# A change to a kernel

A Trainium2 kernel in raw Bass. Each change is traced through the code before it is run; then its result is given, and at the end why.

## The inputs

From the reference program:

~~~python
kernel_name = 'mk_seq_postln_d4_jaxref_r8_d5fde8'
~~~

The reference program's inputs, by name, type and shape:

~~~text
L0_attn_x: float32 [16, 256, 128]
L0_attn_w_down_q: float32 [64, 128]
L0_attn_w_down_kv: float32 [64, 128]
L0_attn_w_up_q: float32 [1024, 64]
L0_attn_w_up_k: float32 [1024, 64]
L0_attn_w_up_v: float32 [1024, 64]
L0_attn_w_out: float32 [128, 1024]
L0_attn_ln_scale: float32 [128]
L0_attn_ln_bias: float32 [128]
L0_ffn_norm_scale: float32 [128]
L0_ffn_w_router: float32 [8, 128]
L0_ffn_w_up: float32 [8, 512, 128]
L0_ffn_w_down: float32 [8, 128, 256]
L1_attn_Wq: float32 [128, 128]
L1_attn_bq: float32 [128]
L1_attn_Wk: float32 [128, 128]
L1_attn_bk: float32 [128]
L1_attn_Wv: float32 [128, 128]
L1_attn_bv: float32 [128]
L1_attn_Wo: float32 [128, 128]
L1_attn_bo: float32 [128]
L1_ffn_centroids: float32 [8, 128]
L1_ffn_routing_bias: float32 [8]
L1_ffn_Wfc_r: float32 [8, 512, 128]
L1_ffn_Wproj_r: float32 [8, 128, 512]
L1_ffn_Wfc_sh: float32 [2, 512, 128]
L1_ffn_Wproj_sh: float32 [2, 128, 512]
L2_attn_Wq: float32 [128, 128]
L2_attn_Wk: float32 [128, 128]
L2_attn_Wv: float32 [128, 128]
L2_attn_Wo: float32 [128, 128]
L2_attn_Wg: float32 [16, 128]
L2_attn_bg: float32 [16]
L2_ffn_router_w: float32 [128, 8]
L2_ffn_router_b: float32 [8]
L2_ffn_w1: float32 [8, 128, 128]
L2_ffn_b1: float32 [8, 128]
L2_ffn_w2: float32 [8, 128, 128]
L2_ffn_b2: float32 [8, 128]
L3_attn_Wq: float32 [128, 128]
L3_attn_bq: float32 [128]
L3_attn_Wk: float32 [128, 128]
L3_attn_bk: float32 [128]
L3_attn_Wv: float32 [128, 128]
L3_attn_bv: float32 [128]
L3_attn_Wa: float32 [16, 128]
L3_attn_ba: float32 [16]
L3_attn_Wb: float32 [16, 128]
L3_attn_bb: float32 [16]
L3_attn_conv_q: float32 [128, 1, 4]
L3_attn_conv_k: float32 [128, 1, 4]
L3_attn_conv_v: float32 [128, 1, 4]
L3_attn_Wo: float32 [128, 128]
L3_attn_bo: float32 [128]
L3_ffn_gate_W: float32 [128, 8]
L3_ffn_W1: float32 [8, 128, 64]
L3_ffn_b1: float32 [8, 64]
L3_ffn_W2: float32 [8, 64, 128]
L3_ffn_b2: float32 [8, 128]
L3_ffn_Ws1: float32 [128, 64]
L3_ffn_bs1: float32 [64]
L3_ffn_Ws2: float32 [64, 128]
L3_ffn_bs2: float32 [128]
L3_ffn_route_scale: float32 []
~~~

## The kernel

This version passes the check below. Parts that the changes do not touch are left out, as marked.

~~~python
from contextlib import ExitStack
import concourse.bass as bass
from concourse import mybir
from concourse.alu_op_type import AluOpType as ALU
F32 = mybir.dt.float32
F16 = mybir.dt.float16
U32 = mybir.dt.uint32
ACT = mybir.ActivationFunctionType
AX_X = mybir.AxisListType.X
P = 128
D = 128
SEQS, SEQ = 16, 256
TOK = SEQS * SEQ
BLK = 512
TPB = BLK // P
NBLK = TOK // BLK
SPB = BLK // SEQ
E = 8
HEADS0, DH0, RANK0 = 16, 64, 64
PAIRS = HEADS0 // 2
UNITS = PAIRS * 2 * SPB
DH = 8
CH0 = 4
CH1 = 4
NSH = 2
CAP = max(int(TOK * 1.25 / E), 4)
STEPS = 8
CPT = 2
TURNS = SEQ // (STEPS * CPT)
NSTEP = STEPS * CPT
LN_EPS = 1e-5
SWAPS = (0,1)
FILL = (0,2,2,2)
NORM_FILL = (28,34,22,20,22,20)
XT_FILL = 4
FILL_2 = (14,)
RMS_EPS = 1e-6
L2_EPS = 1e-6
NEG = -1.0e30
# ... lines 40 to 42 left out
    def __init__(self, sem, per=1):
        self.sem, self.per = sem, per
    def at(self, turn, n=0):
        return turn * self.per + (n + 1)
class Steps:
    def __init__(self, eng, sem, turn, per):
        self.eng, self.sem, self.turn, self.per, self.n = eng, sem, turn, per, 0
    def do(self, instruction):
        instruction.then_inc(self.sem, 1)
        self.n += 1
    def sync(self):
        self.eng.wait_ge(self.sem, self.turn * self.per + self.n)
    def end(self):
        assert self.n == self.per, (self.n, self.per)
def build(nc, t, out):
    with ExitStack() as ctx:
        def sb(name, shape, dt=F32):
            return ctx.enter_context(nc.sbuf_tensor(name, shape, dt))
        def sem(name):
            return ctx.enter_context(nc.semaphore(name))
        ident = sb("ident", [P, P])
        rope_sin = sb("rope_sin", [P, SEQ])
        head_ones = sb("head_ones", [P, P])
# ... lines 66 to 77 left out
        def parts(o, e, c):
            both = big0[:, o:o + e * c * P].bitcast(F16)
            return [both[:, n * e * c * P:(n + 1) * e * c * P].rearrange("p (e c m) -> p e c m", e=e, c=c)
                    for n in range(2)]
# ... lines 82 to 106 left out
        b1_2 = sb("b1_2", [P, E])
        b2_2 = sb("b2_2", [E, P])
        w3a = sb("w3a", [P, 3, P])
        wab3 = sb("wab3", [P, 2, P])
# ... lines 111 to 118 left out
        ws2_3 = sb("ws2_3", [64, P])
        sel_e = sb("sel_e", [P, DH, P])
        LNS, LNB, RMSW, BQ1, BK1, BV1, BG2, BQ3, BK3, BV3, BA3, BB3, BO3, BS3, RS3 = range(15)
        def col(n):
            return cols[:, n:n + 1]
# ... lines 124 to 153 left out
        wts = sb("wts", [P, 2, TPB])
        gates = sb("gates", [P, TPB, E])
        wides = [sb(f"wide{n}", [P, 2 * BLK]) for n in range(8)]
        room = [wides[n // 2][:, (n % 2) * BLK:(n % 2 + 1) * BLK] for n in range(16)]
# ... lines 158 to 161 left out
        ps = [ctx.enter_context(nc.psum_tensor(f"ps{n}", [P, BLK], F32)) for n in range(8)]
        def tiles(ap):
            return ap.rearrange("p (t m) -> p t m", t=TPB)
        def halves(ap):
            return ap.rearrange("p (s q) -> p s q", s=2)
# ... lines 167 to 176 left out
        class Norms:
            def __init__(self, tag, calls, turned):
                self.var = Count(sem(tag + "_var"), calls)
                self.rstd = Count(sem(tag + "_rstd"), calls)
                self.x = Count(sem(tag + "_x"), calls * TPB)
                self.tr = Count(sem(tag + "_tr"), turned)
                self.xt = Count(sem(tag + "_xt"), turned)
        def norm_stats(dve, st, nm, i, c, src):
            for k in range(TPB):
                st.do(dve.bn_stats(stats[:, k, :], src[:, k, :]))
            st.sync()
            st.do(dve.memset(gate_scratch[:, :], 0.0))
            for k in range(TPB):
                last = dve.bn_aggr(mv[:, k, :], stats[:, k, :])
                if k < TPB - 1:
                    st.do(last)
                else:
                    last.then_inc(nm.var.sem, 1)
        def rms_stats(dve, st, nm, i, c, src, sq):
            for k in range(TPB):
                last = dve.tensor_tensor_reduce(out=sq[:, k, :], in0=src[:, k, :], in1=src[:, k, :],
                                                scale=1.0 / D, scalar=0.0, op0=ALU.mult, op1=ALU.add,
                                                accum_out=mv[:, k, 1:2])
                if k < TPB - 1:
                    st.do(last)
                else:
                    last.then_inc(nm.var.sem, 1)
        def norm_rstd(pool, st, nm, i, c, eps):
            pool.wait_ge(nm.var.sem, nm.var.at(i, c))
            st.do(pool.tensor_tensor(vare[:, :], mv[:, :, 1], eps[:, :], ALU.add))
            st.sync()
            pool.tensor_tensor(rstd[:, :], vare[:, :], mhalf[:, 0:TPB], ALU.pow).then_inc(nm.rstd.sem, 1)
        def norm_apply(dve, st, nm, i, c, src, dst, centre=True):
            dve.wait_ge(nm.var.sem, nm.var.at(i, c))
            dve.wait_ge(nm.rstd.sem, nm.rstd.at(i, c))
            for k in range(TPB):
                if centre:
                    last = dve.tensor_scalar(dst[:, k, :], src[:, k, :], mv[:, k, 0:1], rstd[:, k:k + 1],
                                             ALU.subtract, ALU.mult)
                else:
                    last = dve.tensor_scalar(dst[:, k, :], src[:, k, :], rstd[:, k:k + 1], None, ALU.mult)
                last.then_inc(nm.x.sem, 1)
            dve.wait_ge(nm.x.sem, nm.x.at(i, TPB * c + TPB - 1))
        def norm_transpose(pe, nm, i, c, r, src, bank):
            if nm is n1:
                keep_warm(pe, bank, NORM_FILL[r])
            for k in range(TPB):
                pe.wait_ge(nm.x.sem, nm.x.at(i, TPB * c + k))
                last = pe.transpose(bank[:, k * P:(k + 1) * P], src[:, k, :], ident[:, :])
            last.then_inc(nm.tr.sem, 1)
            if nm is n1:
                keep_warm(pe, ps[7], XT_FILL)
        def load_table(act, n, function):
            act.activation(table_scratch[:, n:n + 1], ones[:, :], function)
        def norm_copy(act, nm, i, r, dst, bank, scale=None, bias=None):
            act.wait_ge(nm.tr.sem, nm.tr.at(i, r))
            if scale is None:
                last = act.activation(dst[:, :], bank[:, :], ACT.Copy)
            else:
                last = act.activation(dst[:, :], bank[:, :], ACT.Identity, scale=scale,
                                      bias=0.0 if bias is None else bias)
            last.then_inc(nm.xt.sem, 1)
        def raw_parts():
            flat = lambda v: v.rearrange("p e c m -> p (e c m)")
            yield w_up[0], up0_raw, flat(up0[0]), flat(up0[1])
            for raws, arrived, w in ((up1_raw, w_up[1:], up1), (dn1_raw, w_dn[1:], dn1)):
                for n, raw in enumerate(raws):
                    two_e = slice(2 * n, 2 * n + 2)
                    yield arrived[n], raw[:, :], flat(w[0][:, two_e]), flat(w[1][:, two_e])
            yield w_dn[0], dn0_raw, flat(dn0[0]), flat(dn0[1])
        RAWS = 2 + 2 * (NE1 // 2)
        def hidden_parts(n):
            both = room[n].bitcast(F16)
            return both[:, 0:BLK], both[:, BLK:2 * BLK]
        def split_down(pe, bank, n, w, first, last_chunk, high, low):
            h_h, h_l = hidden_parts(n)
            pe.wait_ge(*high)
            for k in range(TPB):
                for m in range(2):
                    pe.matmul(bank[:, k * P:(k + 1) * P], h_h[:, k * P:(k + 1) * P], w[m],
                              start=(first and k == 0 and m == 0), stop=False, skip_group_check=True)
            pe.wait_ge(*low)
            for k in range(TPB):
                last = pe.matmul(bank[:, k * P:(k + 1) * P], h_l[:, k * P:(k + 1) * P], w[0],
                                 start=False, stop=last_chunk, skip_group_check=True)
            return last
        def low_1_done(i, n):
            if n < CH1:
                return h1_first.sem, h1_first.at(i, n)
            return h1_l[n % 2].sem, h1_l[n % 2].at(i, (n - CH1) // 2)
        def low_1(eng, i, x, odd):
            for n in range(CH1 * x + odd, CH1 * (x + 1), 2) if x else range(CH1):
                eng.wait_ge(h1.sem, h1.at(i, n))
                high, low = hidden_parts(n % (2 * CH1))
                if n < CH1 * x + 2 and x >= 2:
                    eng.wait_ge(dn1_mm.sem, dn1_mm.at(i, x - 2))
                eng.tensor_tensor(low, room[8 + n % 4][:, :], high, ALU.subtract).then_inc(low_1_done(i, n)[0], 1)
        def high_x(act, i, c):
            act.wait_ge(n1.xt.sem, n1.xt.at(i, 1 if c == 0 else 3))
            act.activation(x_h[:, :], x_t[:, :], ACT.Copy).then_inc(xh.sem, 1)
        def low_x(dve, i, c):
            dve.wait_ge(xh.sem, xh.at(i, c))
            dve.tensor_tensor(x_l[:, :], x_t[:, :], x_h[:, :], ALU.subtract).then_inc(xl.sem, 1)
        def split_mm(pe, bank, w, e, c, i, call, first):
            if first:
                pe.wait_ge(xh.sem, xh.at(i, call))
            pe.matmul(bank[:, :], w[0][:, e, c, :], x_h[:, :], start=True, stop=False)
            pe.matmul(bank[:, :], w[1][:, e, c, :], x_h[:, :], start=False, stop=False)
            if first:
                pe.wait_ge(xl.sem, xl.at(i, call))
            return pe.matmul(bank[:, :], w[0][:, e, c, :], x_l[:, :], start=False, stop=True)
        def keep_warm(pe, bank, count):
            for _ in range(count):
                pe.matmul(bank[:, :], up0[0][:, 0, 0, :], up0[0][:, 0, :, :], start=True, stop=True)
        def router_mm(pe, src_t, w, bank, done):
            for k in range(TPB):
                last = pe.matmul(bank[:, k * E:(k + 1) * E], src_t[:, k * P:(k + 1) * P], w[:, :],
                                 start=True, stop=True)
            last.then_inc(done.sem, 1)
        def top_two(dve, st, src):
            st.sync()
            st.do(dve.memset(gate_scratch[:, :], 0.0))
            for k in range(TPB):
                st.do(dve.max(top8[:, k, :], src[:, k, :]))
            st.sync()
            st.do(dve.memset(gate_scratch[:, :], 0.0))
            for k in range(TPB):
                st.do(dve.max_index(top8i[:, k, :], top8[:, k, :], src[:, k, :]))
            st.sync()
            st.do(dve.tensor_copy(top8f[:, :, :], top8i[:, :, 0:2]))
            st.sync()
            for n in range(2):
                st.do(dve.tensor_tensor(oh[:, n, :, :], iota8[:, :].unsqueeze(1).to_broadcast([P, TPB, E]),
                                        top8f[:, :, n:n + 1].to_broadcast([P, TPB, E]), ALU.is_equal))
        def pick_two(dve, st, src):
            st.sync()
            for n in range(2):
                st.do(dve.tensor_tensor(ohs[:, n, :, :], oh[:, n, :, :], src[:, :, :], ALU.mult))
            st.sync()
            st.do(dve.tensor_reduce(two[:, :, :].rearrange("p n t -> p (n t)"),
                                    ohs[:, :, :, :].rearrange("p n t e -> p (n t) e"), AX_X, ALU.add))
        def soft_two(dve, st, first, second, done):
            st.sync()
            dve.tensor_tensor(dif[:, :], first, second, ALU.subtract).then_inc(done.sem, 1)
        def soft_act(act, i, dif_done, done):
            act.wait_ge(dif_done.sem, dif_done.at(i))
            act.activation(wts[:, 0, :], dif[:, :], ACT.Sigmoid)
            act.activation(wts[:, 1, :], dif[:, :], ACT.Sigmoid, scale=-1.0).then_inc(done.sem, 1)
        def soft_in(dve, st, first, second, done):
            st.sync()
            dve.tensor_tensor(dif[:, :], second, first, ALU.subtract).then_inc(done.sem, 1)
        def soft_pool(pool, i, dif_done, done):
            pool.wait_ge(dif_done.sem, dif_done.at(i))
            pool.tensor_tensor(wts[:, 1, :], euler[:, 0:TPB], dif[:, :], ALU.pow).then_inc(done.sem, 1)
        def soft_out(dve, st, i, done):
            dve.wait_ge(done.sem, done.at(i))
            st.do(dve.tensor_scalar(dif[:, :], wts[:, 1, :], 1.0, None, ALU.add))
            st.sync()
            st.do(dve.reciprocal(wts[:, 0, :], dif[:, :]))
            st.sync()
            st.do(dve.tensor_tensor(wts[:, 1, :], wts[:, 1, :], wts[:, 0, :], ALU.mult))
            st.sync()
        def gate_sum(dve, st, dst):
            for n in range(2):
                st.do(dve.tensor_tensor(ohs[:, n, :, :], oh[:, n, :, :],
                                        wts[:, n, :].unsqueeze(2).to_broadcast([P, TPB, E]), ALU.mult))
            st.sync()
            st.do(dve.tensor_tensor(dst, ohs[:, 0, :, :], ohs[:, 1, :, :], ALU.add))
        def gated_add(dve, st, y, gate, src, dst):
            st.sync()
            for k in range(TPB):
                last = dve.scalar_tensor_tensor(out=dst[:, k, :], in0=y[:, k * P:(k + 1) * P],
                                                scalar=gate[:, k, :], in1=src[:, k, :],
                                                op0=ALU.mult, op1=ALU.add)
                if k < TPB - 1:
                    st.do(last)
            return last
# ... lines 354 to 414 left out
        rinv = sb("rinv", [P, 4, 2])
        n2 = Norms("n2", 1, 1)
        fix_mm, fixed, s2_done = sem("fix_mm"), sem("fixed"), sem("s2_done")
        taken2 = Count(sem("taken2"))
        gt2_mm, gt2, bias2_mm = Count(sem("gt2_mm")), Count(sem("gt2")), Count(sem("bias2_mm"))
        xm2 = Count(sem("xm2"), E)
        xm2_mm = Count(sem("xm2_mm"), E)
# ... lines 422 to 450 left out
        vstep2, vstep4 = sem("vstep2"), sem("vstep4")
# ... lines 452 to 455 left out
        load2_b = sb("load2_b", [P, 2, E])
        gt = sb("gt", [E + 1, BLK])
        ss = sb("ss", [P, 8])
        nr = sb("nr", [P, 8])
# ... lines 460 to 462 left out
        HS = SEQS // 2
# ... lines 464 to 468 left out
        def wide(n):
            return wides[n][:, :].rearrange("p (t b e) -> p t b e", t=STEPS, b=SEQS)
        block = ctx.enter_context(nc.Block())
        @block.sync
        def _(sp):
            xv = t["x"].rearrange("b s d -> (b s) d").rearrange("(k p) d -> p k d", p=P)
            sp.dma_start(x_in[:, :, :], xv[:, 0:TPB, :]).then_inc(loaded_x.sem, 16)
            for name, dst in (("ident", ident[:, :]), ("cols", cols[:, :]), ("rope_cos", rope_cos[:, :]),
                              ("rope_sin", rope_sin[:, :]), ("iota8", iota8[:, :]), ("wd0", wd0[:, :]),
                              ("wup0", wup0[:, :]), ("wv0", room[0][:, 0:PAIRS * RANK0]),
# ... lines 479 to 490 left out
            for name, dst in (("up2", up2[:, :, :]), ("dn2", dn2[:, :, :]), ("b1_2", b1_2[:, :]),
                              ("b2_2", b2_2[:, :]), ("w3a", w3a[:, :, :]), ("wab3", wab3[:, :, :]),
                              ("conv3", conv3[:, :, :]), ("wo3", wo3[:, :, :]), ("wr3", wr3[:, :]),
                              ("up3", up3[:, :, :]), ("dn3", dn3[:, :, :]), ("b1_3", b1_3[:, :]),
                              ("b2_3", b2_3[:, :]), ("ws1_3", ws1_3[:, :]), ("ws2_3", ws2_3[:, :]),
                              ("sel_e", sel_e[:, :, :]), ("sel_pair", sel_pair[:, :, :])):
                sp.dma_start(dst, t[name]).then_inc(w_late, 16)
            with sp.Fori(0, NBLK - 1) as i:
# ... lines 499 to 506 left out
        def _(pool):
# ... lines 508 to 511 left out
            for w in range(3):
                pool.memset(padded[w][:, :, :], 0.0).then_inc(consts, 1)
            pool.memset(gt[:, :], 1.0).then_inc(consts, 1)
            pool.memset(load2[:, :, :], 0.0).then_inc(consts, 1)
            pool.wait_ge(consts, 12)
# ... lines 517 to 560 left out
            with pool.Fori(0, NBLK) as i:
                st = Steps(pool, pstep2, i, PPER2)
                pool.wait_ge(taken2.sem, taken2.at(i))
                for e in range(E):
                    if e >= 2:
                        pool.wait_ge(xm2_mm.sem, xm2_mm.at(i, e - 2))
                    pool.tensor_tensor(tiles(room[e % 2][:, :]), x_tok[:, :, :],
                                       gates[:, :, e:e + 1].to_broadcast([P, TPB, P]),
                                       ALU.mult).then_inc(xm2.sem, 1)
                norm_rstd(pool, st, n2, i, 0, eps_ln)
                pool.wait_ge(csl.sem, csl.at(i, 2))
                pool.wait_ge(pre3.sem, pre3.at(i, 4))
# ... lines 573 to 579 left out
            def per_seq(n, t, g):
                v = hist[n].rearrange("p (b t) -> p b t", b=SEQS)[:, g * HS:(g + 1) * HS, bass.ds(t, 1)]
                return v.to_broadcast([P, HS, DH])
            def read_out(i, n):
                h, k = n // STEPS, n % STEPS
                for g in range(2):
                    last = pool.tensor_tensor(wide(4 + h)[:, k, g * HS:(g + 1) * HS, :],
                                              st3[g][(n + 1) % 2][:, :, 0:DH],
                                              per_seq(0, i * NSTEP + n, g), ALU.mult)
                last.then_inc(read.sem, 1)
            def delta_pool(i):
                for n in range(NSTEP):
                    for g in range(2):
                        pool.wait_ge(state[g].sem, i * NSTEP + (n + 1))
                        pool.tensor_tensor(decayed[g][:, :, :], st3[g][n % 2][:, :, 0:DH],
                                           per_seq(3, i * NSTEP + n, g), ALU.mult).then_inc(decay[g].sem, 1)
                    if n >= 1:
                        read_out(i, n - 1)
                for g in range(2):
                    pool.wait_ge(state[g].sem, i * NSTEP + (NSTEP + 1))
                read_out(i, NSTEP - 1)
# ... lines 601 to 609 left out
        def _(act):
            act.wait_ge(w_small, 16 * 22)
            act.wait_ge(consts, 12)
            act.wait_ge(vo_mm, 1)
            act.activation(vo0[:, 0:4, :].rearrange("p a m -> p (a m)"), ps[0][:, :], ACT.Copy).then_inc(vo_done, 1)
            act.activation(vo0[:, 4:8, :].rearrange("p a m -> p (a m)"), ps[1][:, :], ACT.Copy).then_inc(vo_done, 1)
            for arrived, raw, high, low in raw_parts():
                act.wait_ge(arrived, 16)
                act.activation(high, raw, ACT.Copy).then_inc(high_done, 1)
            act.wait_ge(split_done, RAWS)
            with act.Fori(0, NBLK) as i:
                load_table(act, 0, ACT.Exp)
                norm_copy(act, n1, i, 0, h_t, ps[6], scale=col(LNS), bias=col(LNB))
                act.wait_ge(c_mm.sem, c_mm.at(i))
                act.activation(c_t[:, :], ps[7][:, :], ACT.Copy)
                act.activation(ck[:, 0:TPB * RANK0], ps[5][:, 0:TPB * RANK0], ACT.Copy).then_inc(c_cp.sem, 1)
                def copy_qk(p, w):
                    n = 2 * p + w
                    act.wait_ge(qk_mm.sem, qk_mm.at(i, n))
                    if n >= 2:
                        act.wait_ge(qk_rot.sem, qk_rot.at(i, n - 2))
                        act.wait_ge(qk_cos.sem, qk_cos.at(i, n - 2))
                    act.activation(qa[w][:, :], ps[w][:, :], ACT.Copy).then_inc(qk_cp.sem, 1)
                copy_qk(0, 0)
                copy_qk(0, 1)
                for n in range(UNITS + 6):
                    if n >= 4 and (n - 4) % 4 == 3 and n - 4 < UNITS:
                        p = (n - 4) // 4
                        act.wait_ge(pv_mm.sem, pv_mm.at(i, n - 4))
                        if p >= 1:
                            act.wait_ge(y0_mm.sem, y0_mm.at(i, p - 1))
                        act.activation(ovs[:, :], ps[6][:, :], ACT.Copy).then_inc(ov_cp.sem, 1)
                    if n < UNITS:
                        act.wait_ge(sc_max.sem, sc_max.at(i, n))
# ... lines 644 to 653 left out
                    if 0 <= n - 2 < UNITS:
                        m = n - 2
                        act.wait_ge(pt_mm.sem, pt_mm.at(i, m))
                        if m >= 2:
                            act.wait_ge(pv_mm.sem, pv_mm.at(i, m - 2))
                        act.activation(pts[m % 2][:, :], ps[4 + m % 2][:, :], ACT.Copy).then_inc(pt_cp.sem, 1)
                load_table(act, 1, ACT.Silu)
                norm_copy(act, n1, i, 1, x_t, ps[6], scale=col(RMSW))
                high_x(act, i, 0)
                for n in range(2 * E + 1):
# ... lines 664 to 669 left out
                    if n >= 1:
# ... lines 671 to 673 left out
                            act.wait_ge(dn0_mm.sem, dn0_mm.at(i, m // 2 - 2))
                        act.activation(hidden_parts(2 + m % 4)[0], room[8 + m % 4][:, :],
                                       ACT.Copy).then_inc(h0_h.sem, 1)
                load_table(act, 2, ACT.Exp)
                norm_copy(act, n1, i, 2, x_t, ps[6])
                for w, b in enumerate((BQ1, BK1)):
                    act.wait_ge(qkv1_mm.sem, qkv1_mm.at(i, w))
                    act.activation(room[w][:, :], ps[w][:, :], ACT.Square, bias=col(b)).then_inc(qkv1_sq.sem, 1)
                act.wait_ge(qkv1_sq.sem, qkv1_sq.at(i, 1))
                for w in range(2):
                    act.activation(room[2 + w][:, :], room[w][:, :], ACT.Exp, scale=-0.5).then_inc(qkv1_f.sem, 1)
                act.wait_ge(qkv1_mm.sem, qkv1_mm.at(i, 2))
                act.activation(room[4][:, :], ps[2][:, :], ACT.Identity, bias=col(BV1)).then_inc(qkv1_f.sem, 1)
                load_table(act, 3, ACT.Sigmoid)
                norm_copy(act, n1, i, 3, x_t, ps[6])
                high_x(act, i, 1)
                act.wait_ge(rt1.sem, rt1.at(i))
                act.activation(score_r[:, :, :], score_r[:, :, :], ACT.Sigmoid)
                act.activation(score[:, :, :], score[:, :, :], ACT.Sigmoid).then_inc(rsig1.sem, 1)
                def gelu_1(x):
                    for n in range(CH1 * x, CH1 * (x + 1)):
                        act.wait_ge(up1_mm.sem, up1_mm.at(i, n))
                        if x >= 2 and n % CH1 == 0:
                            act.wait_ge(dn1_mm.sem, dn1_mm.at(i, x - 2))
                        if n >= 4:
                            act.wait_ge(*low_1_done(i, n - 4))
                        act.activation(room[8 + n % 4][:, :], ps[n % 4][:, :], ACT.Gelu)
                        act.activation(hidden_parts(n % (2 * CH1))[0], ps[n % 4][:, :],
                                       ACT.Gelu).then_inc(h1.sem, 1)
                for x in range(NE1):
                    gelu_1(x)
                load_table(act, 4, ACT.Exp)
                norm_copy(act, n1, i, 4, x_t, ps[6])
                for w in range(2):
                    act.wait_ge(qk2_mm.sem, qk2_mm.at(i, w))
                    act.activation(room[3 + w][:, :], ps[w][:, :], ACT.Copy,
                                   scale=(float(DH) ** -0.5 if w == 0 else 1.0)).then_inc(qk2_cp.sem, 1)
                for w in range(2):
                    act.wait_ge(qk2_min.sem, qk2_min.at(i, w))
                    act.activation(room[5 + w][:, :], room[1 + w][:, :], ACT.Exp).then_inc(qk2_exp.sem, 1)
                act.wait_ge(qk2_mm.sem, qk2_mm.at(i, 2))
                act.activation(room[0][:, :], ps[2][:, :], ACT.Sigmoid, bias=col(BG2)).then_inc(qk2_cp.sem, 1)
                norm_copy(act, n1, i, 5, x_t, ps[6])
                soft_act(act, i, d2, s2)
            act.wait_ge(w_late, 16 * 17)
            with act.Fori(0, NBLK) as i:
                act.wait_ge(gt2_mm.sem, gt2_mm.at(i))
                act.activation(gt[0:E, :], ps[4][0:E, :], ACT.Copy).then_inc(gt2.sem, 1)
                for e in range(E):
                    act.wait_ge(xm2_mm.sem, xm2_mm.at(i, e))
                    if e >= 2:
                        act.wait_ge(up2_mm.sem, up2_mm.at(i, e - 2))
                    act.activation(room[2 + e % 2][:, :], ps[6 + e % 2][:, :], ACT.Copy).then_inc(xm2_cp.sem, 1)
                    act.wait_ge(up2_mm.sem, up2_mm.at(i, e))
                    if e >= 2:
                        act.wait_ge(dn2_mm.sem, dn2_mm.at(i, e - 2))
                    act.activation(room[4 + e % 2][:, :], ps[e % 2][:, :], ACT.Gelu,
                                   bias=b1_2[:, e:e + 1]).then_inc(h2.sem, 1)
                load_table(act, 5, ACT.Silu)
                norm_copy(act, n2, i, 0, x_t, ps[6])
                for w, b in enumerate((BQ3, BK3, BV3)):
                    act.wait_ge(pre3_mm.sem, pre3_mm.at(i, w))
                    act.activation(padded[w][:, :, 2:2 + SEQ], halves(ps[w][:, :]), ACT.Silu,
                                   bias=col(b)).then_inc(pre3.sem, 1)
                for w in range(3):
                    act.wait_ge(conv.sem, conv.at(i, w))
                    act.activation(room[3 + w][:, :], room[6 + w][:, :], ACT.Silu).then_inc(csl.sem, 1)
                act.wait_ge(csl.sem, csl.at(i, 2))
                act.activation(room[6][:, :], room[3][:, :], ACT.Square)
                act.activation(room[7][:, :], room[4][:, :], ACT.Square).then_inc(sq3.sem, 1)
                for w, b in enumerate((BA3, BB3)):
                    act.wait_ge(pre3_mm.sem, pre3_mm.at(i, 3 + w))
                    act.activation(room[9 + w][:, :], ps[3 + w][:, :], ACT.Sigmoid,
                                   bias=col(b)).then_inc(pre3.sem, 1)
            def copy_rep(i, h):
                act.wait_ge(rep_mm.sem, rep_mm.at(i, h))
                for g in range(2):
                    for e in range(4):
                        for dst, bank in ((wide(h), ps[g]), (gated_keys[h], ps[2 + g])):
                            act.activation(dst[:, :, :, 4 * g + e],
                                           bank[:, e * P:(e + 1) * P].rearrange("p (b t) -> p t b", b=SEQS),
                                           ACT.Copy)
                bvv = hist[2].rearrange("p (b t) -> p t b", b=SEQS)
                act.activation(gated_keys[h][:, :, :, DH], bvv[:, bass.ds(i * NSTEP + h * STEPS, STEPS), :],
                               ACT.Copy).then_inc(rep_cp.sem, 1)
            def delta_act(i, last):
                for h in range(CPT):
                    if h == 0:
                        copy_rep(i, 1)
                    elif not last:
                        copy_rep(i + 1, 0)
                    act.wait_ge(o3_mm.sem, o3_mm.at(i, h))
                    o3v = hist[0].rearrange("p (b t) -> p b t", b=SEQS)
                    act.activation(o3v[:, :, bass.ds(i * NSTEP + h * STEPS, STEPS)],
                                   ps[4 + h][:, 0:STEPS * SEQS].rearrange("p (b t) -> p b t", b=SEQS),
                                   ACT.Identity, bias=col(BO3)).then_inc(o3.sem, 1)
            copy_rep(0, 0)
            with act.Fori(0, TURNS - 1) as i:
                delta_act(i, False)
            delta_act(TURNS - 1, True)
            with act.Fori(0, NBLK) as i:
                act.wait_ge(o3.sem, CPT * TURNS)
                act.activation(room[0][:, :], hist[0][:, bass.ds(i * BLK, BLK)], ACT.Copy).then_inc(o3_st.sem, 1)
                norm_copy(act, n4, i, 0, x_t, ps[6])
                act.wait_ge(sig3_in.sem, sig3_in.at(i))
                act.activation(score_r[:, :, :], score[:, :, :], ACT.Sigmoid).then_inc(sig3.sem, 1)
                for p in range(E // 2 + 1):
                    act.wait_ge(up3_mm.sem, up3_mm.at(i, p))
                    if p < E // 2:
                        act.activation(room[1 + p][:, :], ps[p % 2][:, :], ACT.Gelu,
                                       bias=b1_3[:, p:p + 1]).then_inc(h3.sem, 1)
                    else:
                        act.activation(room[1 + p][0:64, :], ps[p % 2][0:64, :], ACT.Gelu,
                                       bias=cols[0:64, BS3:BS3 + 1]).then_inc(h3.sem, 1)
                act.wait_ge(gt3_mm.sem, gt3_mm.at(i))
                act.activation(gt[0:E, :], ps[4][0:E, :], ACT.Copy).then_inc(gt3.sem, 1)
        @block.tensor
        def _(pe):
            pe.wait_ge(w_small, 16 * 22)
            for p in range(PAIRS):
                src = (room[1] if p < 4 else room[2])[:, (p % 4) * P:(p % 4 + 1) * P]
                for j in range(2):
                    rows = slice(j * 64, j * 64 + 64)
# ... lines 797 to 802 left out
            with pe.Fori(0, NBLK) as i:
# ... lines 804 to 811 left out
                def project(p, w):
                    rows = slice(w * 64, w * 64 + 64)
                    if p >= 1:
                        pe.wait_ge(qk_cp.sem, qk_cp.at(i, 2 * (p - 1) + w))
                    pe.matmul(ps[w][:, :], wup0[rows, p * P:(p + 1) * P], c_t[rows, :],
                              start=True, stop=True).then_inc(qk_mm.sem, 1)
# ... lines 818 to 820 left out
                for n in range(UNITS + 6):
# ... lines 822 to 833 left out
                    if 0 <= n - 2 < UNITS:
# ... lines 835 to 839 left out
                        for kt in range(2):
                            for q in range(2):
                                last = pe.transpose(ps[4 + m % 2][:, kt * SEQ + q * P:kt * SEQ + (q + 1) * P],
                                                    ex[m % 2][:, q * SEQ + kt * P:q * SEQ + (kt + 1) * P],
                                                    ident[:, :])
                        last.then_inc(pt_mm.sem, 1)
                    if 0 <= n - 3 < UNITS:
# ... lines 847 to 872 left out
                def up_0(e):
                    for c in range(2):
                        n = 2 * e + c
                        if n >= 2:
                            pe.wait_ge(h0.sem, h0.at(i, n - 2))
                        for g in range(2):
                            last = split_mm(pe, ps[2 * c + g], up0, e, 2 * g + c, i, 0, n == 0 and g == 0)
                        last.then_inc(up0_mm.sem, 1)
# ... lines 881 to 905 left out
                def up_1(x):
                    for c in range(CH1):
                        n = CH1 * x + c
                        if n >= CH1:
                            pe.wait_ge(h1.sem, h1.at(i, n - CH1))
                        split_mm(pe, ps[n % 4], up1, x, c, i, 1, n == 0).then_inc(up1_mm.sem, 1)
                up_1(0)
                for x in range(NE1):
                    if x + 1 < NE1:
                        up_1(x + 1)
                    o = max(x - 1, 0)
                    if o >= 2 and x >= 2:
                        pe.wait_ge(acc1.sem, acc1.at(i, o - 2))
                    for c in range(CH1):
                        n = CH1 * x + c
                        last = split_down(pe, ps[4 + o % 2], n % (2 * CH1), [w[:, x, c, :] for w in dn1],
                                          c == 0 and x != 1, c == CH1 - 1,
                                          (h1.sem, h1.at(i, n)), low_1_done(i, n))
                    last.then_inc(dn1_mm.sem, 1)
                norm_transpose(pe, n1, i, 5, 4, x_tok, ps[6])
                pe.wait_ge(n1.xt.sem, n1.xt.at(i, 4))
                for w, wt in enumerate((w2a[:, 0, :], w2a[:, 1, :], wg2[:, :])):
                    pe.matmul(ps[w][:, :], wt, x_t[:, :], start=True, stop=True).then_inc(qk2_mm.sem, 1)
                def value_2(j):
                    if j >= 2:
                        pe.wait_ge(kv2.sem, kv2.at(i, j - 2))
                    pe.matmul(ps[3 + j % 2][:, :], wv2[:, j, :], x_t[:, :], start=True, stop=True).then_inc(v2_mm.sem, 1)
                value_2(0)
                value_2(1)
                for j in range(DH):
                    if j + 2 < DH:
                        value_2(j + 2)
                    if j == 0:
                        keep_warm(pe, ps[7], FILL_2[0])
                    pe.wait_ge(qs2.sem, qs2.at(i, j))
                    for k in range(TPB):
                        last = pe.matmul(ps[7][:, k * P:(k + 1) * P], room[9 + j % 2][:, k * P:(k + 1) * P],
                                         wo2[:, j, :], start=(j == 0 and k == 0), stop=(j == DH - 1),
                                         skip_group_check=True)
                    last.then_inc(y2_mm.sem, 1)
                norm_transpose(pe, n1, i, 6, 5, x_tok, ps[6])
                pe.wait_ge(n1.xt.sem, n1.xt.at(i, 5))
                router_mm(pe, x_t, wr2, ps[7], r2_mm)
            pe.wait_ge(s2_done, 1)
            for n in range(2):
                last = pe.matmul(ps[0][0:E, n:n + 1], load2[:, n, :], ones[:, :], start=True, stop=True)
            last.then_inc(fix_mm, 1)
            pe.wait_ge(w_late, 16 * 17)
            with pe.Fori(0, NBLK) as i:
                pe.wait_ge(taken2.sem, taken2.at(i))
                for k in range(TPB):
                    last = pe.transpose(ps[4][0:E, k * P:(k + 1) * P], gates[:, k, :], ident[:, :])
                last.then_inc(gt2_mm.sem, 1)
                pe.wait_ge(gt2.sem, gt2.at(i))
                for k in range(TPB):
                    last = pe.matmul(ps[5][:, k * P:(k + 1) * P], gt[0:E, k * P:(k + 1) * P], b2_2[:, :],
                                     start=True, stop=True)
                last.then_inc(bias2_mm.sem, 1)
                def turn_2(e):
                    pe.wait_ge(xm2.sem, xm2.at(i, e))
                    if e >= 2:
                        pe.wait_ge(xm2_cp.sem, xm2_cp.at(i, e - 2))
                    for k in range(TPB):
                        last = pe.transpose(ps[6 + e % 2][:, k * P:(k + 1) * P],
                                            room[e % 2][:, k * P:(k + 1) * P], ident[:, :])
                    last.then_inc(xm2_mm.sem, 1)
                turn_2(0)
                for e in range(E + 1):
                    if e + 1 < E:
                        turn_2(e + 1)
                    if e < E:
                        pe.wait_ge(xm2_cp.sem, xm2_cp.at(i, e))
                        if e >= 2:
                            pe.wait_ge(h2.sem, h2.at(i, e - 2))
                        pe.matmul(ps[e % 2][:, :], up2[:, e, :], room[2 + e % 2][:, :],
                                  start=True, stop=True).then_inc(up2_mm.sem, 1)
                    if e >= 1:
                        m = e - 1
                        pe.wait_ge(h2.sem, h2.at(i, m))
                        if m >= 2:
                            pe.wait_ge(acc2.sem, acc2.at(i, m - 2))
                        for k in range(TPB):
                            last = pe.matmul(ps[2 + m % 2][:, k * P:(k + 1) * P],
                                             room[4 + m % 2][:, k * P:(k + 1) * P], dn2[:, m, :],
                                             start=True, stop=True)
                        last.then_inc(dn2_mm.sem, 1)
                norm_transpose(pe, n2, i, 0, 0, x_tok, ps[6])
                pe.wait_ge(n2.xt.sem, n2.xt.at(i))
                for w in range(5):
                    wt = w3a[:, w, :] if w < 3 else wab3[:, w - 3, :]
                    pe.matmul(ps[w][:, :], wt, x_t[:, :], start=True, stop=True).then_inc(pre3_mm.sem, 1)
                pe.wait_ge(sq3.sem, sq3.at(i))
                for w in range(2):
                    for k in range(TPB):
                        last = pe.matmul(ps[5][:, w * TPB + k:w * TPB + k + 1],
                                         room[6 + w][:, k * P:(k + 1) * P], ones[:, :], start=True, stop=True)
                last.then_inc(ss3_mm.sem, 1)
                pe.wait_ge(rn3.sem, rn3.at(i))
                for w in range(2):
                    for k in range(TPB):
                        n = w * TPB + k
                        last = pe.matmul(ps[6 + w][:, k * P:(k + 1) * P], rn[:, n:n + 1].to_broadcast([P, P]),
                                         ident[:, :], start=True, stop=True)
                    last.then_inc(rb3_mm.sem, 1)
            def replicate(i, h, first):
                if first:
                    pe.wait_ge(taken3.sem, NBLK)
                else:
                    pe.wait_ge(rep_cp.sem, i * CPT + h)
                for n, src in enumerate((hist[1], hist[4])):
                    kv = src.rearrange("p (b t) -> p b t", b=SEQS)[:, :, bass.ds(i * NSTEP + h * STEPS, STEPS)]
                    for e in range(DH):
                        last = pe.matmul(ps[2 * n + e // 4][:, (e % 4) * P:(e % 4 + 1) * P], sel_e[:, e, :], kv,
                                         start=True, stop=True)
                last.then_inc(rep_mm.sem, 1)
            def project_3(i, h):
                pe.wait_ge(read.sem, read.at(i, STEPS * (h + 1) - 1))
                for e in range(DH):
                    last = pe.matmul(ps[4 + h][:, 0:STEPS * SEQS], wo3[:, e, :],
                                     wide(4 + h)[:, :, :, e].rearrange("p t b -> p b t"),
                                     start=(e == 0), stop=(e == DH - 1))
                last.then_inc(o3_mm.sem, 1)
            def delta_pe(i, last):
                replicate(i, 1, False)
                project_3(i, 0)
                if not last:
                    replicate(i + 1, 0, False)
                project_3(i, 1)
# ... lines 1034 to 1037 left out
            with pe.Fori(0, NBLK) as i:
                pe.wait_ge(o3_st.sem, o3_st.at(i))
                for k in range(TPB):
                    last = pe.transpose(ps[6][:, k * P:(k + 1) * P], room[0][:, k * P:(k + 1) * P], ident[:, :])
                last.then_inc(o3_tr.sem, 1)
                norm_transpose(pe, n4, i, 0, 0, x_tok, ps[6])
                pe.wait_ge(n4.xt.sem, n4.xt.at(i))
                router_mm(pe, x_t, wr3, ps[7], r3_mm)
                for p in range(E // 2 + 1):
                    if p >= 2:
                        pe.wait_ge(h3.sem, h3.at(i, p - 2))
                    if p < E // 2:
                        last = pe.matmul(ps[p % 2][:, :], up3[:, p, :], x_t[:, :], start=True, stop=True)
                    else:
                        last = pe.matmul(ps[p % 2][0:64, :], ws1_3[:, :], x_t[:, :], start=True, stop=True)
                    last.then_inc(up3_mm.sem, 1)
                pe.wait_ge(g3.sem, g3.at(i))
                for k in range(TPB):
                    last = pe.transpose(ps[4][0:E, k * P:(k + 1) * P], gates[:, k, :], ident[:, :])
                last.then_inc(gt3_mm.sem, 1)
                pe.wait_ge(gt3.sem, gt3.at(i))
                def gate_rows(p):
                    if p >= 2:
                        pe.wait_ge(hg3.sem, hg3.at(i, p - 2))
                    pe.matmul(ps[2 + p % 2][:, :], sel_pair[:, p, :], gt[0:E, :],
                              start=True, stop=True).then_inc(gb3_mm.sem, 1)
                gate_rows(0)
                gate_rows(1)
                pe.wait_ge(h3.sem, h3.at(i, E // 2))
                for k in range(TPB):
                    pe.matmul(ps[5][:, k * P:(k + 1) * P], gt[0:E + 1, k * P:(k + 1) * P], b2_3[:, :],
                              start=(k == 0), stop=False, skip_group_check=True)
                for k in range(TPB):
# ... lines 1071 to 1083 left out
        def _(dve):
# ... lines 1085 to 1092 left out
            with dve.Fori(0, NBLK) as i:
# ... lines 1094 to 1097 left out
                def swapped(p, w):
                    n = 2 * p + w
                    dve.wait_ge(qk_cp.sem, qk_cp.at(i, n))
                    if n >= 2:
                        dve.wait_ge(qk_rot.sem, qk_rot.at(i, n - 2))
                    st.sync()
                    st.do(dve.memset(gate_scratch[:, :], 0.0))
                    dve.stream_shuffle(sinm[w][:, :], qa[w][:, :], swap).then_inc(qk_swap.sem, 1)
                def rotate(p, w):
                    n = 2 * p + w
                    dve.wait_ge(qk_cos.sem, qk_cos.at(i, n))
                    dve.wait_ge(qk_sin.sem, qk_sin.at(i, n))
                    if p >= 2:
                        dve.wait_ge(sc_mm.sem, sc_mm.at(i, 4 * (p - 2) + 3))
                    dve.tensor_tensor(rot[w][p % 2][:, :], sinm[w][:, :], cosm[w][:, :],
                                      ALU.add).then_inc(qk_rot.sem, 1)
# ... lines 1114 to 1154 left out
                def gated_hidden(e):
                    for c in range(2):
                        n = 2 * e + c
                        dve.wait_ge(sl0.sem, sl0.at(i, n))
                        if n >= 4:
                            dve.wait_ge(h0_h.sem, h0_h.at(i, n - 4))
                            dve.wait_ge(h0_l.sem, h0_l.at(i, n - 4))
                        dve.tensor_tensor(room[8 + n % 4][:, :], ps[2 * c][:, :], room[n % 2][:, :],
                                          ALU.mult).then_inc(h0.sem, 1)
                gated_hidden(0)
                soft_out(dve, st, i, s0)
                gate_sum(dve, st, gates[:, :, :])
                for e in range(E):
                    if e + 1 < E:
                        gated_hidden(e + 1)
                    dve.wait_ge(dn0_mm.sem, dn0_mm.at(i, e))
                    if e >= 1:
                        dve.wait_ge(acc0.sem, acc0.at(i, e - 1))
                    gated_add(dve, st, ps[4 + e % 2], gates[:, :, e:e + 1],
                              x_new if e else tiles(room[6][:, :]), x_new).then_inc(acc0.sem, 1)
                st.sync()
                dve.wait_ge(acc0.sem, acc0.at(i, E - 1))
# ... lines 1177 to 1203 left out
                soft_out(dve, st, i, s1)
                gate_sum(dve, st, gates[:, :, :])
                st.sync()
                for x in range(1, NSH + 1):
# ... lines 1208 to 1210 left out
                for e in range(E):
# ... lines 1212 to 1214 left out
                    dve.wait_ge(acc1.sem, acc1.at(i, e))
                    gated_add(dve, st, ps[4 + (e + 1) % 2], gates[:, :, e:e + 1], x_new,
                              x_new).then_inc(acc1.sem, 1)
                st.sync()
# ... lines 1219 to 1234 left out
                def key_value(j):
                    dve.wait_ge(v2_mm.sem, v2_mm.at(i, j))
                    if j >= 2:
                        dve.wait_ge(sc2.sem, sc2.at(i, j - 2))
                    dve.tensor_tensor(room[11 + j % 2][:, :], ps[3 + j % 2][:, :], room[2][:, :],
                                      ALU.mult).then_inc(kv2.sem, 1)
# ... lines 1241 to 1283 left out
            with dve.Fori(0, NBLK) as i:
                st = Steps(dve, vstep2, i, VPER2)
                st.do(dve.tensor_scalar(gates[:, :, :], gate2[:, bass.ds(i * TPB, TPB), :], 1.0, None, ALU.mult))
                dve.tensor_scalar(x_tok[:, :, :], keep[:, bass.ds(i * TPB, TPB), :], 1.0, None, ALU.mult).then_inc(taken2.sem, 1)
                dve.wait_ge(taken2.sem, taken2.at(i))
                dve.wait_ge(bias2_mm.sem, bias2_mm.at(i))
                st.do(dve.tensor_tensor(x_nf, x_tf, ps[5][:, :], ALU.add))
                for e in range(E):
                    dve.wait_ge(dn2_mm.sem, dn2_mm.at(i, e))
                    if e >= 1:
                        dve.wait_ge(acc2.sem, acc2.at(i, e - 1))
                    gated_add(dve, st, ps[2 + e % 2], gates[:, :, e:e + 1], x_new, x_new).then_inc(acc2.sem, 1)
                st.sync()
                dve.wait_ge(acc2.sem, acc2.at(i, E - 1))
                norm_stats(dve, st, n2, i, 0, x_new)
                norm_apply(dve, st, n2, i, 0, x_new, x_tok)
                st.do(dve.tensor_scalar(keep[:, bass.ds(i * TPB, TPB), :], x_tok[:, :, :], 1.0, None, ALU.mult))
                for w in range(3):
# ... lines 1302 to 1304 left out
                    for k in range(1, 4):
# ... lines 1306 to 1309 left out
                        if k < 3:
                            st.do(last)
                        else:
                            last.then_inc(conv.sem, 1)
                dve.wait_ge(ss3_mm.sem, ss3_mm.at(i))
# ... lines 1315 to 1364 left out
            with dve.Fori(0, NBLK) as i:
# ... lines 1366 to 1384 left out
                st.sync()
                gate_sum(dve, st, gates[:, :, :])
                st.sync()
                dve.memset(gate_scratch[:, :], 0.0).then_inc(g3.sem, 1)
# ... lines 1389 to 1400 left out
def rope_tables():
    import numpy as np
    inv = 1.0 / 10000.0 ** (np.arange(0, DH0, 2, dtype=np.float32) / DH0)
    freqs = np.outer(np.arange(SEQ, dtype=np.float32), inv)
    cos = np.concatenate([np.cos(freqs), np.cos(freqs)], -1)[:, ::2]
    sin = np.concatenate([np.sin(freqs), np.sin(freqs)], -1)[:, ::2]
    cos_rows = np.repeat(cos.T, 2, axis=0)
    sin_rows = np.repeat(sin.T, 2, axis=0)
    sin_rows[0::2] *= -1.0
    return (np.tile(cos_rows, (2, 1)).astype(np.float32), np.tile(sin_rows, (2, 1)).astype(np.float32))
def kernel(**inputs):
# ... lines 1412 to 1416 left out
    def rows(v):
        return np.broadcast_to(v, (P,) + v.shape)
    def column(v):
        return np.broadcast_to(v.reshape(-1, 1), (v.size, 1)) if v.size == P else rows(v.reshape(1))
    cos, sin = rope_tables()
    eye = np.eye(P, dtype=np.float32)
    head = np.arange(P) // DH
    a["x"] = g["L0_attn_x"]
    a["ident"] = eye
    a["rope_cos"], a["rope_sin"] = cos, sin
    a["iota8"] = rows(np.arange(E, dtype=np.float32))
    a["head_ones"] = (head[:, None] == head[None, :]).astype(np.float32)
    a["sel_e"] = np.stack([((head[:, None] == head[None, :]) & (np.arange(P)[:, None] % DH == e))
                           for e in range(DH)], 1).astype(np.float32)
    a["sel_pair"] = np.stack([np.arange(E)[:, None] == 2 * p + np.arange(P)[None, :] // 64
# ... lines 1432 to 1463 left out
    a["dn2"] = g["L2_ffn_w2"].transpose(1, 0, 2)
    a["b1_2"], a["b2_2"] = g["L2_ffn_b1"].T, g["L2_ffn_b2"]
    a["w3a"] = np.stack([g["L3_attn_Wq"].T, g["L3_attn_Wk"].T, g["L3_attn_Wv"].T], 1)
    a["wab3"] = np.stack([per_head(g["L3_attn_Wa"]).T, per_head(g["L3_attn_Wb"]).T], 1)
# ... lines 1468 to 1477 left out
    for name, v in a.items():
# ... lines 1479 to 1482 left out
        t[name] = nc.dram_tensor("in_" + name, v.shape, F32, kind="ExternalInput").ap()
    out = nc.dram_tensor("out", (SEQS, SEQ, D), F32, kind="ExternalOutput").ap()
# ... lines 1485 to 1487 left out
~~~

## The check

Each version is built for the chip and then run in the instruction-level simulator with its race detector on. The run must end, and the outputs must be finite and agree with the reference within bounds. A version can fail by a data race, a semaphore race, a deadlock, NaN or inf, wrong values, a read of memory that it has not written, or a refusal by the build. The simulator fills memory that was never written with NaN and refuses most reads of bytes that still belong to an earlier tile.

## Change 1, to the kernel above

~~~diff
--- before.py
+++ after.py
@@ -220,12 +220,18 @@
         def norm_transpose(pe, nm, i, c, r, src, bank):
             if nm is n1:
                 keep_warm(pe, bank, NORM_FILL[r])
+            elif nm is n2:
+                keep_warm_32(pe, bank, 5)
+            else:
+                keep_warm_32(pe, ps[3], 5)
             for k in range(TPB):
                 pe.wait_ge(nm.x.sem, nm.x.at(i, TPB * c + k))
                 last = pe.transpose(bank[:, k * P:(k + 1) * P], src[:, k, :], ident[:, :])
             last.then_inc(nm.tr.sem, 1)
             if nm is n1:
                 keep_warm(pe, ps[7], XT_FILL)
+            else:
+                keep_warm_32(pe, ps[7], 1)
         def load_table(act, n, function):
             act.activation(table_scratch[:, n:n + 1], ones[:, :], function)
         def norm_copy(act, nm, i, r, dst, bank, scale=None, bias=None):
@@ -288,6 +294,9 @@
         def keep_warm(pe, bank, count):
             for _ in range(count):
                 pe.matmul(bank[:, :], up0[0][:, 0, 0, :], up0[0][:, 0, :, :], start=True, stop=True)
+        def keep_warm_32(pe, bank, count):
+            for _ in range(count):
+                pe.matmul(bank[:, :], ident[:, :], sel_e[:, 0:4, :], start=True, stop=True)
         def router_mm(pe, src_t, w, bank, done):
             for k in range(TPB):
                 last = pe.matmul(bank[:, k * E:(k + 1) * E], src_t[:, k * P:(k + 1) * P], w[:, :],
@@ -717,13 +726,14 @@
                 soft_act(act, i, d2, s2)
             act.wait_ge(w_late, 16 * 17)
             with act.Fori(0, NBLK) as i:
-                act.wait_ge(gt2_mm.sem, gt2_mm.at(i))
-                act.activation(gt[0:E, :], ps[4][0:E, :], ACT.Copy).then_inc(gt2.sem, 1)
                 for e in range(E):
                     act.wait_ge(xm2_mm.sem, xm2_mm.at(i, e))
                     if e >= 2:
                         act.wait_ge(up2_mm.sem, up2_mm.at(i, e - 2))
                     act.activation(room[2 + e % 2][:, :], ps[6 + e % 2][:, :], ACT.Copy).then_inc(xm2_cp.sem, 1)
+                    if e == 0:
+                        act.wait_ge(gt2_mm.sem, gt2_mm.at(i))
+                        act.activation(gt[0:E, :], ps[4][0:E, :], ACT.Copy).then_inc(gt2.sem, 1)
                     act.wait_ge(up2_mm.sem, up2_mm.at(i, e))
                     if e >= 2:
                         act.wait_ge(dn2_mm.sem, dn2_mm.at(i, e - 2))
@@ -952,15 +962,6 @@
             last.then_inc(fix_mm, 1)
             pe.wait_ge(w_late, 16 * 17)
             with pe.Fori(0, NBLK) as i:
-                pe.wait_ge(taken2.sem, taken2.at(i))
-                for k in range(TPB):
-                    last = pe.transpose(ps[4][0:E, k * P:(k + 1) * P], gates[:, k, :], ident[:, :])
-                last.then_inc(gt2_mm.sem, 1)
-                pe.wait_ge(gt2.sem, gt2.at(i))
-                for k in range(TPB):
-                    last = pe.matmul(ps[5][:, k * P:(k + 1) * P], gt[0:E, k * P:(k + 1) * P], b2_2[:, :],
-                                     start=True, stop=True)
-                last.then_inc(bias2_mm.sem, 1)
                 def turn_2(e):
                     pe.wait_ge(xm2.sem, xm2.at(i, e))
                     if e >= 2:
@@ -970,9 +971,18 @@
                                             room[e % 2][:, k * P:(k + 1) * P], ident[:, :])
                     last.then_inc(xm2_mm.sem, 1)
                 turn_2(0)
+                for k in range(TPB):
+                    last = pe.transpose(ps[4][0:E, k * P:(k + 1) * P], gates[:, k, :], ident[:, :])
+                last.then_inc(gt2_mm.sem, 1)
                 for e in range(E + 1):
                     if e + 1 < E:
                         turn_2(e + 1)
+                    if e == 1:
+                        pe.wait_ge(gt2.sem, gt2.at(i))
+                        for k in range(TPB):
+                            last = pe.matmul(ps[5][:, k * P:(k + 1) * P], gt[0:E, k * P:(k + 1) * P],
+                                             b2_2[:, :], start=True, stop=True)
+                        last.then_inc(bias2_mm.sem, 1)
                     if e < E:
                         pe.wait_ge(xm2_cp.sem, xm2_cp.at(i, e))
                         if e >= 2:
~~~

### Trace

1. Hunks in order.
- `norm_transpose`: for `n2`, five fp32 matmuls into `bank` (`ps[6]`) before the transposes. For any other norm that is not `n1` (the call shown is `n4`), five into `ps[3]`. After `nm.tr`, one into `ps[7]` for both.
- New `keep_warm_32`: stationary `ident[:, :]`, moving `sel_e[:, 0:4, :]`, start and stop true.
- ACT phase 2: the `gt` copy and `gt2` increment move after the e=0 `xm2_cp` copy.
- PE phase 2: the `taken2` wait is removed. The gate transposes into `ps[4]` now follow `turn_2(0)`, and the bias matmuls into `ps[5]` sit at e=1, after `turn_2(2)`.

2. Operands of the new matmul. `ident` is [128, 128] F32, and `sel_e` is [P, 8, P] F32 by default dtype, so `0:4` gives 4*128 = 512 moving columns. The output is 512 fp32 = 2048 bytes, one bank. The passing `keep_warm` has the same form, a 2-D bank against a 4 x 128 moving view, and fp32 operands with N=512 occur in `up2[:, e, :]` against `room[2]`. Both operands are in SBUF and the output in PSUM, within the one-bank rule of the Trainium skill's PSUM page.

3. Are `sel_e` and the names ready at first use? The late list has up2, dn2, b1_2, b2_2, w3a, wab3, conv3, wo3, wr3, up3, dn3, b1_3, b2_3, ws1_3, ws2_3, sel_e, sel_pair: 17 names. PE executes `pe.wait_ge(w_late, 16 * 17)` before the phase 2 loop, so all 272 increments have arrived. `n2` and `keep_warm_32` are bound in `build` before the engine blocks run. For `n1` the first branch is taken and nothing changes.

4. Warm matmuls into `ps[6]` for `n2`. Last readers of `ps[6]`: ACT's copy at e=6, incrementing `xm2_cp`. PE at loop e=6 executes `pe.wait_ge(xm2_cp.sem, xm2_cp.at(i, 6))`, value 8i+7, before `up2`. The warm calls come after the whole loop, so that read is complete. DVE at that time reads `ps[2 + e % 2]`, another bank. The four transposes then overwrite `ps[6]` in PE order; the skill says matmuls complete in program order. ACT reads only after `n2.tr`. No data survives from the warm result.

5. One warm matmul into `ps[7]` after `n2.tr`. Its last reader is ACT's e=7 copy, and PE waited for `xm2_cp.at(i, 7)` = 8i+8. The next writer is the `rb3` matmul on PE itself, start=True, column slices covering 512. The reader of that result follows `rb3_mm`, later than the warm write. Trip i+1's `turn_2(1)` writes `ps[7]` as before.

6. `n4` uses `ps[3]`, not its bank. Could `ps[6]` be why? `ps[6]` holds the `o3_tr` transposes there, which another engine must still read; `ps[3]` avoids that. First trip: `ps[3]` was last filled by `replicate` and read by ACT in `copy_rep`. ACT runs its last `copy_rep(TURNS-1, 1)` before the o3 activations, and `o3_st` follows a wait for `o3.sem` at CPT*TURNS = 32. PE waits `o3_st.at(0)` = 1, so the read is done.

7. `ps[3]` on trip 1 and trip 7. The previous use is `gate_rows(3)`, bank 2+3%2 = 3, read by the producer of `hg3`. The remaining down matmuls consume gated hidden rows, but PE's waits for `hg3` of p=2 and 3 are in the left-out lines 1071 to 1083. What is printed: `gate_rows(p)` for p>=2 waits `hg3` of p-2, and the down projection needs the `hg3` product for every p. The last `hg3` wait itself is not visible, which leaves a small residue of doubt. In the `n4` loop `ps[3]` is not an accumulating bank in the printed part: `ps[5]` holds the bias group.

8. `ps[7]` for `n4`. The warm matmul comes after PE waited the first four `n4.x` of trip i. DVE increments those in trip i, after finishing its trip i-1 reading of the router result. `router_mm` then rewrites `ps[7]` columns 0..31 with start=True, and its reader waits for `r3_mm`. Closed by `pe.wait_ge(nm.x.sem, nm.x.at(i, TPB * c + k))`.

9. Removed `taken2` wait on PE. Does anything still order DVE's writes of `gates` before the transposes? `turn_2(0)` waits `xm2.at(i, 0)` = 8i+1. Pool issues that increment only after `pool.wait_ge(taken2.sem, taken2.at(i))`, and Pool itself reads `gates` there. The DVE writes `gates` first and `x_tok` second, with `taken2` on the second, in a strict FIFO engine. So the chain DVE to Pool to PE gives the same guarantee.

10. `ps[4]` across trips. Its previous reader is ACT's w=1 sigmoid from `ps[3 + w]`, incrementing `pre3` at index 4. Pool waits `pre3.at(i, 4)` in trip i before reaching trip i+1's `xm2`. PE's `xm2` wait in trip i+1 therefore covers it. For `ps[5]`, the reader of `ss3_mm` results is DVE in trip i, before its trip i+1 `taken2`; also covered. On trip 0, phase 1's readers precede DVE's first `taken2`.

11. Deadlock walk, trip 0. PE: `turn_2(0)`, xm2_mm=1; gates transposed, gt2_mm=1; `turn_2(1)` needs only xm2=2, which Pool gives without `xm2_mm`. ACT: xm2_cp=1, then gt2_mm is met, gt2=1, then it waits up2_mm=1. PE: xm2_cp>=1, up2_mm=1. ACT: h2=1, then xm2_cp=2 at e=1. PE e=1: `turn_2(2)` needs xm2=3 (Pool needs xm2_mm=1) and xm2_cp=1, both met; gt2=1 is met; bias2_mm=1; xm2_cp=2; up2_mm=2; h2=1, dn2_mm=1. DVE, waiting for bias2_mm, now proceeds and gives acc2. PE first needs acc2 at m=2, e=3. Nothing waits backwards. A middle trip adds 8 to the per-expert counts and 1 to the others; at e=8 there is no `up2` and m=7 closes the loop.

12. Reuse of `gt` and `room[2]`. ACT rewrites `gt` in trip i+1 after gt2_mm(i+1), which PE issues after the trip i bias matmuls. `room[2]` is now written before the gt2_mm wait, but after `xm2_mm.at(i, 0)`, itself behind PE's trip i-1 matmuls and Pool's `taken2`. `gates` is rewritten in trip i+1 only after DVE passed bias2_mm(i), which follows the transposes. DVE's read of `ps[5]` waits `bias2_mm`, so it does not meet the bias write of its own trip; that of the next trip is covered as in step 10.

13. Weighing. All semaphore totals are unchanged and no order was lost. The riskiest new access is the `n4` warm write to `ps[3]` on trips after the first, whose closing `hg3` wait is probably in left-out lines; among printed ones the gate transposes after the removed wait are closed by `pe.wait_ge(xm2.sem, xm2.at(i, e))`. The forecast is that the version passes.

Verdict before the run: it passes the check (chance of passing: 90 in 100).

### Result

The version passed the check.

## Why change 1 passed

A near version failed with a data race:

~~~text
PsumBankConflict: PSUM bank conflict (core 0): DVE READ(ps6) and the earlier PE WRITE(ps6) both use PSUM bank 6, partitions 0-31, and nothing orders them: the earlier instruction is PE instruction #13811 and engine DVE is only synchronized with PE instructions through #13806.
Prior Instruction I-5017 :  PE Matmult out=[dt.float32@ps6_set:[[512, 128], [1, 512]]] in=[dt.float32@sel_e_set:[[1024, 128], [1, 512]], dt.float32@ident_set:[[128, 128], [1, 128]]] start_tensor_calc=True stop_tensor_calc=True tile_size=(128, 128) tile_position=(0, 0) 
[cut]
~~~

From that version to this one:

~~~diff
--- before.py
+++ after.py
@@ -224,5 +224,5 @@
                 keep_warm_32(pe, bank, 5)
             else:
-                keep_warm_32(pe, bank, 5)
+                keep_warm_32(pe, ps[3], 5)
             for k in range(TPB):
                 pe.wait_ge(nm.x.sem, nm.x.at(i, TPB * c + k))
~~~

The easiest place to break is the warm-up in `norm_transpose` for `n4`. On that path PE has just transposed `room[0]` into `ps[6]` and raised `o3_tr`. The near version then wrote `keep_warm_32(pe, bank, 5)` into the same bank.

The message gives `DVE READ(ps6)` against a PE write from `sel_e` and `ident`, with DVE synchronized only through PE #13806 while the writer is #13811. The gap of five fits five warm matmuls after the last `o3_tr` transpose, the fifth being named. That #13806 is this transpose is likely; the ids are not mapped to lines.

The passing version writes `ps[3]` instead. PE writes `ps[6]` again only after `pe.wait_ge(nm.x.sem, nm.x.at(i, TPB * c + k))`, and the norm output should depend on DVE having taken the transposed data; the DVE lines that read `ps[6]` are left out, so this is inferred from the message and the pass.

For `n2`, `ps[6]` is safe. Its last reader is ACT's e=6 copy, and PE passed `pe.wait_ge(xm2_cp.sem, xm2_cp.at(i, e))` at e=6, value 8i+7.

The deciding rule is in the message: two engines on one bank and partitions need an order. The PSUM skill page states the same by bank and quadrant. PE order alone never protects a DVE read.

The removed `taken2` wait is covered by `xm2`, which Pool raises only after its own `taken2` wait.

The trace in hindsight. The forecast was right. Step 6 decided it: it saw that `ps[6]` holds the `o3_tr` result "another engine must still read", which is the near version's fault; the message names that engine as DVE. Step 4 closed `n2` and step 9 the removed wait.

Step 7 rested on left-out lines for the last `hg3` wait and for where `gate_rows(3)` is called, and step 8 on the unprinted `r3_mm` reader. The pass shows that the checker found no race there; it settles nothing about the chip.

To carry over. When filler matmuls are put before a norm's transposes, check for each caller that every other engine's last read of the chosen bank is already behind a wait that PE has passed. A helper's bank can be free for one norm and still hold an unread result for another.
